# Reordering of the per-layer projection prologue across the tensor, scalar and vector engines

A Trainium2 kernel in raw Bass, reviewed for correctness before it was run.

## The reference

~~~python
import numpy as np
import jax
import jax.numpy as jnp
def _softmax(x, axis=-1):
    return jax.nn.softmax(x, axis=axis)
def _gelu(x):
    return jax.nn.gelu(x, approximate=True)
def _silu(x):
    return jax.nn.silu(x)
def _sigmoid(x):
    return jax.nn.sigmoid(x)
def _layernorm(x, axis=-1, eps=1e-5):
    m = jnp.mean(x, axis=axis, keepdims=True)
    v = jnp.var(x, axis=axis, keepdims=True)
    return (x - m) / jnp.sqrt(v + eps)
def _scatter_add(tgt, idx, src, axis=0):
    return tgt.at[idx].add(src)
def _segment_sum(src, seg, n):
    return jax.ops.segment_sum(src, seg, n)
kernel_name = 'mk_conv_seq_d2_conv_nchw256_57440d'
def setup_inputs(seed: int = 0):
    np.random.seed(seed)
    _w = jnp.asarray
    def _rec_inputs():
        import jax
        import jax.numpy as jnp
        _gk = jax.random.key(seed)
        x = -0.0002928 + 1 * jax.random.normal(jax.random.fold_in(_gk, 1), (4, 256, 64, 64), jnp.float32)
        return x
    x = _rec_inputs()
    def _L0_conv_setup():
        import jax, jax.numpy as jnp
        import numpy as np
        B, C, W, H = (4, 256, 64, 64)
        D = C // 8
        key = jax.random.key(seed)
        k1, k2, k3, k4, k5 = jax.random.split(key, 5)
        return {'x': jax.random.normal(k1, (B, C, W, H), dtype=jnp.float32), 'q_weight': jax.random.normal(k2, (D, C), dtype=jnp.float32) * 0.05, 'k_weight': jax.random.normal(k3, (D, C), dtype=jnp.float32) * 0.05, 'v_weight': jax.random.normal(k4, (C, C), dtype=jnp.float32) * 0.05, 'gamma': jax.random.normal(k5, (1,), dtype=jnp.float32)}
    _L0_conv_all = _L0_conv_setup()
    _L0_conv_in = {k: v for k, v in _L0_conv_all.items() if k in ('q_weight', 'k_weight', 'v_weight', 'gamma', )}
    del _L0_conv_all
    def _L1_conv_setup():
        import jax, jax.numpy as jnp
        import numpy as np
        key = jax.random.key(seed)
        ks = jax.random.split(key, 6)
        B, C, W, H = (4, 256, 64, 64)
        Ci = C // 8
        s = 0.05
        return {'x': jax.random.normal(ks[0], (B, C, W, H), dtype=jnp.float32), 'wf': jax.random.normal(ks[1], (Ci, C), dtype=jnp.float32) * s, 'bf': jnp.zeros((Ci,), dtype=jnp.float32), 'wg': jax.random.normal(ks[2], (Ci, C), dtype=jnp.float32) * s, 'bg': jnp.zeros((Ci,), dtype=jnp.float32), 'wh': jax.random.normal(ks[3], (Ci, C), dtype=jnp.float32) * s, 'bh': jnp.zeros((Ci,), dtype=jnp.float32), 'wv': jax.random.normal(ks[4], (C, Ci), dtype=jnp.float32) * s, 'bv': jnp.zeros((C,), dtype=jnp.float32), 'gamma': jax.random.normal(ks[5], (1,), dtype=jnp.float32) * 0.1}
    _L1_conv_all = _L1_conv_setup()
    _L1_conv_in = {k: v for k, v in _L1_conv_all.items() if k in ('wf', 'bf', 'wg', 'bg', 'wh', 'bh', 'wv', 'bv', 'gamma', )}
    del _L1_conv_all
    return {
        "x": x,
        "L0_conv_q_weight": _L0_conv_in["q_weight"],
        "L0_conv_k_weight": _L0_conv_in["k_weight"],
        "L0_conv_v_weight": _L0_conv_in["v_weight"],
        "L0_conv_gamma": _L0_conv_in["gamma"],
        "L1_conv_wf": _L1_conv_in["wf"],
        "L1_conv_bf": _L1_conv_in["bf"],
        "L1_conv_wg": _L1_conv_in["wg"],
        "L1_conv_bg": _L1_conv_in["bg"],
        "L1_conv_wh": _L1_conv_in["wh"],
        "L1_conv_bh": _L1_conv_in["bh"],
        "L1_conv_wv": _L1_conv_in["wv"],
        "L1_conv_bv": _L1_conv_in["bv"],
        "L1_conv_gamma": _L1_conv_in["gamma"],
    }
def reference(x, L0_conv_q_weight, L0_conv_k_weight, L0_conv_v_weight, L0_conv_gamma, L1_conv_wf, L1_conv_bf, L1_conv_wg, L1_conv_bg, L1_conv_wh, L1_conv_bh, L1_conv_wv, L1_conv_bv, L1_conv_gamma):
    import jax
    import jax.numpy as jnp
    def _L0_conv_ref(x, q_weight, k_weight, v_weight, gamma):
        import jax, jax.numpy as jnp
        import numpy as np
        B, C, W, H = (4, 256, 64, 64)
        D = C // 8
        b, c, w, h = x.shape
        n = w * h
        xf = x.reshape(b, c, n)
        q = jnp.einsum('dc,bcn->bdn', q_weight, xf)
        k = jnp.einsum('dc,bcn->bdn', k_weight, xf)
        v = jnp.einsum('oc,bcn->bon', v_weight, xf)
        energy = jnp.einsum('bdi,bdj->bij', q, k)
        attn = jax.nn.softmax(energy, axis=-1)
        out = jnp.einsum('bcj,bij->bci', v, attn)
        out = out.reshape(b, c, w, h)
        return gamma[0] * out + x
    def _L1_conv_ref(x, wf, bf, wg, bg, wh, bh, wv, bv, gamma):
        import jax, jax.numpy as jnp
        import numpy as np
        B, C, W, H = x.shape
        N = W * H
        xf = x.reshape(B, C, N)
        f = jnp.einsum('bcn,oc->bon', xf, wf) + bf[:, None]
        g = jnp.einsum('bcn,oc->bon', xf, wg) + bg[:, None]
        h = jnp.einsum('bcn,oc->bon', xf, wh) + bh[:, None]
        logits = jnp.einsum('bcq,bck->bqk', f, g)
        attn = jax.nn.softmax(logits, axis=-1)
        x0 = jnp.einsum('bck,bqk->bcq', h, attn)
        v = jnp.einsum('bcn,oc->bon', x0, wv) + bv[:, None]
        v = v.reshape(B, C, W, H)
        return v * gamma[0] + x
    def _gn(v, G=32, eps=1e-5):
        B_, C_, H_, W_ = v.shape
        g = v.reshape(B_, G, C_ // G, H_, W_)
        m = jnp.mean(g, axis=(2, 3, 4), keepdims=True)
        s = jnp.var(g, axis=(2, 3, 4), keepdims=True)
        return ((g - m) / jnp.sqrt(s + eps)).reshape(v.shape)
    def _ln_c(v, eps=1e-6):
        m = jnp.mean(v, axis=1, keepdims=True)
        s = jnp.var(v, axis=1, keepdims=True)
        return (v - m) / jnp.sqrt(s + eps)
    def _ln_t(v, eps=1e-5):
        m = jnp.mean(v, axis=-1, keepdims=True)
        s = jnp.var(v, axis=-1, keepdims=True)
        return (v - m) / jnp.sqrt(s + eps)
    def _to_tokens(v):
        B_, C_, H_, W_ = v.shape
        return v.reshape(B_, C_, H_ * W_).transpose(0, 2, 1)
    def _from_tokens(t, like):
        B_, C_, H_, W_ = like.shape
        return t.transpose(0, 2, 1).reshape(B_, C_, H_, W_)
    x = _L0_conv_ref(x, L0_conv_q_weight, L0_conv_k_weight, L0_conv_v_weight, L0_conv_gamma)
    x = _L1_conv_ref(x, L1_conv_wf, L1_conv_bf, L1_conv_wg, L1_conv_bg, L1_conv_wh, L1_conv_bh, L1_conv_wv, L1_conv_bv, L1_conv_gamma)
    return x
_drawn_inputs = setup_inputs
def setup_inputs(seed=0):
    import zlib
    import numpy as np
    out = dict(_drawn_inputs(seed))
    spreads = {'L1_conv_bf': (0.0, 0.8),
     'L1_conv_bg': (0.0, 0.8),
     'L1_conv_bh': (0.0, 0.8),
     'L1_conv_bv': (0.0, 0.8)}
    factors = {'L1_conv_wf': 6.906, 'L1_conv_wg': 6.792, 'L1_conv_wh': 6.804, 'L1_conv_wv': 6.628}
    for name, (base, spread) in spreads.items():
        noise = np.random.default_rng([zlib.crc32(name.encode()), seed]).standard_normal(out[name].shape)
        drawn = base * np.exp(spread * noise) if base else spread * noise
        out[name] = jnp.asarray(drawn.astype(out[name].dtype))
    for name, factor in factors.items():
        out[name] = (out[name] * factor).astype(out[name].dtype)
    return out
~~~

## The kernel before

This version passed the check below.

~~~python
from contextlib import ExitStack
import concourse.bass as bass
from concourse import mybir
F32 = mybir.dt.float32
F32R = mybir.dt.float32r
ALU = mybir.AluOpType
ACT = mybir.ActivationFunctionType
AX = mybir.AxisListType
P = 128
BATCH, C, N, D = 4, 256, 64 * 64, 32
CT = C // P
KT = N // P
QB = 512
NBLK = N // QB
SUB = QB // P
CHUNK = QB
NCH = N // CHUNK
STACK = 3 * D
MAXROW = STACK
KROWS = STACK + 2
HW = 2 * D + 1
L0_POOL = (5, 13, 21, 29)
L1_POOL = (4, 6, 9, 11, 13, 15, 17, 20, 22, 24, 26, 28, 31)
L1_FULL = (7, 14, 21, 25)
L1_HI_DVE = (30, 1)
RING = 8
E_RING = 4
PRIMED = RING
AHEAD = 5
SPLIT_AHEAD = 4
MXSTEPS = 23
LATE = 4
NMX = 3
HI = [["act" if j % 2 == 0 else "dve" for j in range(KT)],
      ["full" if j in L1_FULL else "dve" if j in L1_HI_DVE else "act" for j in range(KT)]]
LO = [["pool" if j in L0_POOL else "dve" for j in range(KT)],
      ["full" if j in L1_FULL else "pool" if j in L1_POOL else "dve" for j in range(KT)]]
COPY_HI = ["dve", "act"]
HI_STEPS = [2, 4]
LO_STEPS = [4, 2]
def count(kinds, kind, g, j):
    return g * kinds.count(kind) + sum(kinds[t % KT] == kind for t in range(j + 1))
def row_tiles(step):
    return [u for u in range(SUB * NCH) if u * MXSTEPS // (SUB * NCH) == step]
def last_row_step(s):
    return (NCH * s + NCH - 1) * MXSTEPS // (SUB * NCH)
def build(nc, x, wqk, wv, wh, wo, gamma, b_fg, b_h, b_o, out):
    nc.disable_value_cache = True
    with ExitStack() as ctx:
        def sb(name, shape, dt=F32):
            return ctx.enter_context(nc.sbuf_tensor(name, shape, dt))
        def bank(name):
            return ctx.enter_context(nc.psum_tensor(name, [P, QB], F32))
        def sem(name):
            return ctx.enter_context(nc.semaphore(name))
        def sems(name):
            return [sem(f"{name}{layer}") for layer in range(2)]
        x_sb = sb("x_sb", [P, CT, N])
        qs = sb("q_stack", [P, N], F32R)
        ks = sb("k_stack", [P, N], F32R)
        q_now = sb("q_now", [STACK, SUB, P], F32R)
        v_hi = sb("v_hi", [P, KT, C], F32R)
        v_lo = sb("v_lo", [P, KT, C], F32R)
        h_f = sb("h_f", [P, KT, D])
        h_st = sb("h_st", [P, KT, HW], F32R)
        h_full = sb("h_full", [P, len(L1_FULL), HW])
        e_t = sb("e_t", [P, E_RING, QB])
        e_full = sb("e_full", [P, 2, QB])
        p_hi = sb("p_hi", [P, RING, QB], F32R)
        p_lo = sb("p_lo", [P, RING, QB], F32R)
        r_all = sb("r_all", [P, QB])
        o_t = sb("o_t", [P, CT, QB])
        xs = sb("xs", [HW, QB])
        xt = sb("xt", [P, SUB, HW])
        xn = sb("xn", [P, SUB, D])
        x0n = sb("x0n", [D, QB])
        negmax = sb("negmax", [P, SUB, NCH])
        lpart = sb("lpart", [P, SUB, NCH])
        wgt = sb("wgt", [P, SUB, NCH])
        wl = sb("wl", [P, SUB, NCH])
        nm = sb("nm", [P, SUB])
        nm_cols = sb("nm_cols", [P, SUB, KROWS], F32R)
        lsum = sb("lsum", [P, SUB])
        linv = sb("linv", [P, SUB])
        r_col = sb("r_col", [P, SUB])
        l1inv = sb("l1inv", [P, SUB])
        l1r = sb("l1r", [P, SUB])
        ident = sb("ident", [P, P])
        wqk_sb = sb("wqk_sb", [P, 2, CT, 2 * D])
        wv_sb = sb("wv_sb", [P, CT, C])
        wh_sb = sb("wh_sb", [P, CT, D])
        wo_sb = sb("wo_sb", [D, C])
        gam = sb("gam", [P, 2])
        bqk = sb("bqk", [2 * D, 2])
        bh_sb = sb("bh_sb", [P, D])
        bo_sb = sb("bo_sb", [P, CT])
        gbo = sb("gbo", [P, CT])
        st = [bank("st0"), bank("st1")]
        mx = [bank(f"mx{i}") for i in range(NMX)]
        acc = [bank("acc0"), bank("acc1")]
        aux = bank("aux")
        w_in, zeroed, ident_ok, gbo_ok = sem("w_in"), sem("zeroed"), sem("ident_ok"), sem("gbo_ok")
        x_in, out_done = [sem(f"x_in{n}") for n in range(NBLK)], sem("out_done")
        qk_psum, qk_hi, qk_lo = sems("qk_psum"), sems("qk_hi"), sems("qk_lo")
        v_psum, v_hi_ok, v_ok = sems("v_psum"), sems("v_hi_ok"), sems("v_ok")
        hf_ok, full_ok = sem("hf_ok"), sem("full_ok")
        q_now_ok = sems("q_now_ok")
        rows_psum, rowmax_ok, rowsum_ok = sems("rows_psum"), sems("rowmax_ok"), sem("rowsum_ok")
        nm_step, nm_rowpsum, nm_rows = sems("nm_step"), sems("nm_rowpsum"), sems("nm_rows")
        wgt_ok, l_step = sem("wgt_ok"), sem("l_step")
        st_psum, exp_ok = sems("st_psum"), sems("exp_ok")
        hi_ok = [{e: sem(f"hi_{e}{n}") for e in ("act", "dve")} for n in range(2)]
        lo_ok = [{e: sem(f"lo_{e}{n}") for e in ("dve", "pool")} for n in range(2)]
        pv_done, acc0_done = sems("pv_done"), sem("acc0_done")
        r_psum, r_ok = sem("r_psum"), sem("r_ok")
        evac, y_ok = [sem("evac_c0"), sem("evac_c1")], sem("y_ok")
        xs_ok, xt_psum, xt_ok, ep_step = sem("xs_ok"), sem("xt_psum"), sem("xt_ok"), sem("ep_step")
        x0_psum, x0_ok, o_psum, o_ok = sem("x0_psum"), sem("x0_ok"), sem("o_psum"), sem("o_ok")
        block = ctx.enter_context(nc.Block())
        ZEROED = 6
        def cols(ib, at=0, n=QB):
            return bass.ds(ib * QB + at, n)
        def e_read(eng, g, j, layer):
            kind = LO[layer][j % KT]
            if kind != "full":
                eng.wait_ge(lo_ok[layer][kind], count(LO[layer], kind, g, j))
        def take_lo(eng, kind, g, j, layer, free):
            if LO[layer][j % KT] != kind:
                return
            by = HI[layer][j % KT]
            eng.wait_ge(hi_ok[layer][by], count(HI[layer], by, g, j))
            if free:
                eng.wait_ge(pv_done[layer], PRIMED + g * KT + j + 1 - RING)
            eng.tensor_tensor(p_lo[:, j % RING, :], e_t[:, j % E_RING, :], p_hi[:, j % RING, :].bitcast(F32),
                              ALU.subtract).then_inc(lo_ok[layer][kind], 1)
        def blocks(eng, body, first_differs):
            if first_differs:
                body(0, True, False)
            with_first = 1 if first_differs else 0
            with eng.Fori(with_first, NBLK - 1) as ib:
                body(ib, False, False)
            body(NBLK - 1, False, True)
        @block.sync
        def _(eng):
            eng.sem_inc(out_done, PRIMED)
            def load(b, n):
                at = slice(n * QB, (n + 1) * QB)
                eng.dma_start(x_sb[:, :, at], x[b].rearrange("(k p) n -> p k n", p=P)[:, :, at])\
                   .then_inc(x_in[n], 16)
            def store(b, ib):
                eng.wait_ge(o_ok, PRIMED + (b * NBLK + ib) * 2 + 2)
                eng.dma_start(out[b].rearrange("(k p) n -> p k n", p=P)[:, :, cols(ib)],
                              o_t[:, :, :]).then_inc(out_done, 16)
            for sbuf, dram in ((wqk_sb[:, :, :, :], wqk), (wv_sb[:, :, :], wv), (wh_sb[:, :, :], wh),
                               (wo_sb[:, :], wo), (gam[:, :], gamma), (bh_sb[:, :], b_h),
                               (bo_sb[:, :], b_o), (bqk[:, 1:2], b_fg)):
                eng.dma_start(sbuf, dram).then_inc(w_in, 16)
            for n in range(NBLK):
                load(0, n)
            for b in range(BATCH):
                for n in range(NBLK):
                    store(b, n)
                    if b < BATCH - 1:
                        load(b + 1, n)
            eng.wait_ge(out_done, PRIMED + 16 * BATCH * NBLK)
        @block.gpsimd
        def _(eng):
            eng.sem_inc(y_ok, PRIMED)
            eng.memset(ident[:, :], 0.0).then_inc(ident_ok, 1)
            eng.wait_ge(ident_ok, 1)
            eng.affine_select(out=ident[:, :], in_=ident[:, :], compare_op=ALU.not_equal, fill=1.0,
                              base=0, pattern=[[-1, P]], channel_multiplier=1).then_inc(ident_ok, 1)
            def fill(g, blk, s, layer):
                eng.wait_ge(rows_psum[layer], (g - 1) * SUB * NCH + NCH * (s + 1))
                eng.tensor_copy(q_now[:, s, :], qs[0:STACK, cols(blk, s * P, P)])\
                   .then_inc(q_now_ok[layer], 1)
            def residual(g, ib):
                for c in range(CT):
                    eng.wait_ge(evac[c], PRIMED + g + 1)
                    ins = eng.tensor_tensor(x_sb[:, c, cols(ib)], x_sb[:, c, cols(ib)], o_t[:, c, :], ALU.add)
                ins.then_inc(y_ok, 1)
            with eng.Fori(0, BATCH) as b:
                for layer in range(2):
                    g0 = b * NBLK
                    for j in range(SPLIT_AHEAD):
                        take_lo(eng, "pool", g0, j, layer, False)
                    def body(ib, fills, last):
                        g = g0 + ib
                        for j in range(KT):
                            if not last or j + SPLIT_AHEAD < KT:
                                take_lo(eng, "pool", g, j + SPLIT_AHEAD, layer, True)
                            for s in range(SUB):
                                if fills and j == last_row_step(s) + 1:
                                    fill(g + 2, ib + 2, s, layer)
                        if layer == 0:
                            residual(g, ib)
                    with eng.Fori(0, NBLK - 2) as ib:
                        body(ib, True, False)
                    body(NBLK - 2, False, False)
                    body(NBLK - 1, False, True)
        @block.tensor
        def _(eng):
            def project_qk(g0, n, layer):
                if n > 1:
                    eng.wait_ge(qk_lo[layer], LO_STEPS[layer] * (g0 + n - 1))
                for k in range(CT):
                    mm = eng.matmul(st[n % 2][0:2 * D, :], wqk_sb[:, layer, k, :],
                                    x_sb[:, k, n * QB:(n + 1) * QB], start=(k == 0), stop=(k == 1))
                mm.then_inc(qk_psum[layer], 1)
            def project_v(g0, pair):
                if pair >= 2:
                    eng.wait_ge(v_ok[0], 2 * g0 + pair - 1)
                for i in range(2):
                    t = 2 * pair + i
                    for k in range(CT):
                        mm = eng.matmul(acc[pair % 2][:, i * C:(i + 1) * C], x_sb[:, k, t * P:(t + 1) * P],
                                        wv_sb[:, k, :], start=(i == 0 and k == 0), stop=(i == 1 and k == 1),
                                        skip_group_check=True)
                mm.then_inc(v_psum[0], 1)
            def project_h(t):
                half, i = divmod(t, KT // 2)
                for k in range(CT):
                    mm = eng.matmul(acc[half][:, i * D:(i + 1) * D], x_sb[:, k, t * P:(t + 1) * P],
                                    wh_sb[:, k, :], start=(i == 0 and k == 0), stop=(i == KT // 2 - 1 and k == 1),
                                    skip_group_check=True)
                if i == KT // 2 - 1:
                    mm.then_inc(v_psum[1], 1)
            def rows(g, u, s, c, layer, free):
                if free:
                    used = rowsum_ok if layer == 0 else rowmax_ok[1]
                    before = u - NMX if u >= NMX else max(v for v in range(SUB * NCH) if v % NMX == u) - SUB * NCH
                    eng.wait_ge(used, g * SUB * NCH + before + 1)
                eng.matmul(mx[u % NMX][:, :], q_now[:, s, :], ks[0:STACK, c * CHUNK:(c + 1) * CHUNK],
                           start=True, stop=True).then_inc(rows_psum[layer], 1)
            def first_row(g, c, s, layer):
                if s == 0:
                    eng.wait_ge(qk_lo[layer], LO_STEPS[layer] * (g + c + 1))
                    if c == 0:
                        eng.wait_ge(q_now_ok[layer], g * SUB + SUB)
                rows(g, SUB * c + s, s, c, layer, SUB * c + s >= NMX)
            def max_rows(g, s, layer, groups):
                eng.wait_ge(nm_step[layer], 3 * (g * SUB + groups))
                return eng.transpose(aux[0:KROWS, s * P:(s + 1) * P], nm_cols[:, s, :].bitcast(F32), ident[:, :])
            def factor_rows(g):
                eng.wait_ge(l_step, 4 * (g * SUB + SUB))
                for s in range(SUB):
                    mm = eng.transpose(aux[:, s * P:(s + 1) * P], r_col[:, s:s + 1].to_broadcast([P, P]),
                                       ident[:, :])
                mm.then_inc(r_psum, 1)
            def scores_t(g, ib, j, layer, free):
                if j % KT == 0:
                    eng.wait_ge(nm_rows[layer], (g + j // KT) * SUB + SUB)
                if free:
                    eng.wait_ge(exp_ok[layer], g * KT + j - 1)
                eng.matmul(st[j % 2][:, :], ks[0:KROWS, (j % KT) * P:(j % KT + 1) * P],
                           qs[0:KROWS, cols(ib + j // KT)], start=True, stop=True).then_inc(st_psum[layer], 1)
            def sums0(g, j):
                eng.wait_ge(lo_ok[0][LO[0][j]], count(LO[0], LO[0][j], g, j))
                a, b = p_hi[:, j % RING, :], p_lo[:, j % RING, :]
                for c in range(CT):
                    hi, lo = v_hi[:, j, c * P:(c + 1) * P], v_lo[:, j, c * P:(c + 1) * P]
                    if j == 0:
                        eng.wait_ge(evac[c], PRIMED + g)
                    eng.matmul(acc[c][:, :], hi, a, start=(j == 0), stop=False)
                    eng.matmul(acc[c][:, :], lo, a, start=False, stop=False)
                    mm = eng.matmul(acc[c][:, :], hi, b, start=False, stop=(j == KT - 1))
                    if c == 0 and j == KT - 1:
                        mm.then_inc(acc0_done, 1)
                mm.then_inc(pv_done[0], 1)
            def sums1(g, j):
                kind = LO[1][j]
                if kind == "full":
                    eng.wait_ge(exp_ok[1], g * KT + j + 1)
                else:
                    eng.wait_ge(lo_ok[1][kind], count(LO[1], kind, g, j))
                if j == 0:
                    eng.wait_ge(xs_ok, PRIMED + g)
                if kind == "full":
                    terms = [(h_full[:, L1_FULL.index(j), :], e_full[:, L1_FULL.index(j) % 2, :])]
                else:
                    terms = [(h_st[:, j, :], p[:, j % RING, :]) for p in (p_hi, p_lo)]
                for n, (h, p) in enumerate(terms):
                    mm = eng.matmul(acc[0][0:HW, :], h, p, start=(j == 0 and n == 0),
                                    stop=(j == KT - 1 and n == len(terms) - 1))
                mm.then_inc(pv_done[1], 1)
            def turn_sums(g):
                eng.wait_ge(xs_ok, PRIMED + g + 1)
                for s in range(SUB):
                    mm = eng.transpose(aux[:, s * HW:(s + 1) * HW], xs[:, s * P:(s + 1) * P], ident[0:HW, 0:HW])
                mm.then_inc(xt_psum, 1)
            def turn_back(g):
                eng.wait_ge(ep_step, 4 * g + 4)
                for s in range(SUB):
                    mm = eng.transpose(aux[0:D, s * P:(s + 1) * P], xn[:, s, :], ident[:, :])
                mm.then_inc(x0_psum, 1)
            def widen(g):
                eng.wait_ge(x0_ok, g + 1)
                for c, to in enumerate((acc[1], aux)):
                    eng.matmul(to[:, :], wo_sb[:, c * P:(c + 1) * P], x0n[:, :], start=True, stop=True)\
                       .then_inc(o_psum, 1)
            for done in pv_done:
                eng.sem_inc(done, PRIMED)
            eng.wait_ge(w_in, 16 * 8)
            eng.wait_ge(ident_ok, 2)
            eng.wait_ge(zeroed, ZEROED)
            with eng.Fori(0, BATCH) as b:
                for layer in range(2):
                    g0 = b * NBLK
                    for n in range(NBLK):
                        if layer == 0:
                            eng.wait_ge(x_in[n], 16 * (b + 1))
                        else:
                            eng.wait_ge(y_ok, PRIMED + g0 + n + 1)
                        for s in range(SUB):
                            if n:
                                first_row(g0, n - 1, s, layer)
                            if s < 2:
                                continue
                            if s == 2:
                                project_qk(g0, n, layer)
                            if layer == 0:
                                if n == 0 and s == 3:
                                    eng.wait_ge(o_ok, PRIMED + 2 * g0)
                                project_v(g0, 2 * n + s - 2)
                            else:
                                if s == 2 and n % (NBLK // 2) == 0:
                                    eng.wait_ge(evac[2 * n // NBLK], PRIMED + g0 + NBLK)
                                for t in range(2):
                                    project_h(4 * n + 2 * (s - 2) + t)
                    for s in range(SUB):
                        first_row(g0, NBLK - 1, s, layer)
                    for s in range(SUB):
                        mm = max_rows(g0, s, layer, SUB)
                    mm.then_inc(nm_rowpsum[layer], SUB)
                    for j in range(AHEAD):
                        if j == AHEAD - 1:
                            eng.wait_ge(v_ok[layer], 2 * g0 + 2 * NBLK if layer == 0 else 2 * b + 2)
                            if layer == 1:
                                eng.wait_ge(full_ok, len(L1_FULL) * (b + 1))
                        scores_t(g0, 0, j, layer, j >= 2)
                    def body(ib, first, last):
                        g = g0 + ib
                        for j in range(KT):
                            if not last or j + AHEAD < KT:
                                scores_t(g, ib, j + AHEAD, layer, True)
                            if not last:
                                for u in row_tiles(j):
                                    if u % NCH == 0:
                                        eng.wait_ge(q_now_ok[layer], (g + 1) * SUB + u // NCH + 1)
                                    rows(g + 1, u, u // NCH, u % NCH, layer, True)
                                for s in range(SUB):
                                    if j == last_row_step(s) + LATE:
                                        if s:
                                            eng.wait_ge(nm_rows[layer], (g + 1) * SUB + s)
                                        elif layer == 0:
                                            eng.wait_ge(r_ok, PRIMED + g + 1)
                                        elif not first:
                                            eng.wait_ge(x0_ok, g)
                                        if layer == 1 and s == 1 and not first:
                                            eng.wait_ge(o_ok, PRIMED + 2 * g)
                                        max_rows(g + 1, s, layer, s + 1).then_inc(nm_rowpsum[layer], 1)
                            if layer == 0:
                                if j == 2:
                                    factor_rows(g)
                                sums0(g, j)
                            else:
                                if not first and j == 2:
                                    turn_sums(g - 1)
                                if not first and j == 7:
                                    turn_back(g - 1)
                                if not first and j == 11:
                                    if not last:
                                        eng.wait_ge(nm_rows[1], (g + 1) * SUB + 1)
                                    widen(g - 1)
                                sums1(g, j)
                    blocks(eng, body, layer == 1)
                    if layer == 1:
                        turn_sums(g0 + NBLK - 1)
                        turn_back(g0 + NBLK - 1)
                        widen(g0 + NBLK - 1)
        @block.scalar
        def _(eng):
            def stack_hi(g0, n, layer):
                for r, (to, places) in enumerate(((qs, (0, 2)), (ks, (0, 1)))):
                    for i, at in enumerate(places if COPY_HI[layer] == "act" else places[:1]):
                        if i == 0 and r == 0:
                            eng.wait_ge(qk_psum[layer], g0 + n + 1)
                        eng.activation(to[at * D:(at + 1) * D, n * QB:(n + 1) * QB],
                                       st[n % 2][r * D:(r + 1) * D, :], ACT.Identity,
                                       bias=bqk[r * D:(r + 1) * D, layer:layer + 1]).then_inc(qk_hi[layer], 1)
            def first_queries(g, blk, layer):
                if blk == 0:
                    eng.wait_ge(qk_lo[layer], LO_STEPS[layer] * g + LO_STEPS[layer] // 2)
                else:
                    eng.wait_ge(rows_psum[layer], (g + 1) * SUB * NCH)
                eng.activation(q_now[:, :, :], qs[0:STACK, blk * QB:(blk + 1) * QB].bitcast(F32), ACT.Copy)\
                   .then_inc(q_now_ok[layer], SUB)
            def rowsum(g, u, s, c):
                eng.wait_ge(rowmax_ok[0], g * SUB * NCH + u + 1)
                eng.activation(mx[u % NMX][:, :], mx[u % NMX][:, :], ACT.Exp, bias=negmax[:, s, c:c + 1],
                               accum_out=lpart[:, s, c:c + 1]).then_inc(rowsum_ok, 1)
            def weights(g, s, first):
                eng.wait_ge(nm_step[0], 3 * g * SUB + (SUB if first else 3 * s + 1))
                eng.activation(wgt[:, s, :], negmax[:, s, :], ACT.Exp, scale=-1.0,
                               bias=nm[:, s:s + 1]).then_inc(wgt_ok, 1)
            def put_max_rows(g, blk, s, n, layer):
                eng.wait_ge(nm_rowpsum[layer], g * SUB + s + n)
                eng.activation(qs[MAXROW:KROWS, cols(blk, s * P, n * P)], aux[MAXROW:KROWS, s * P:(s + n) * P],
                               ACT.Copy).then_inc(nm_rows[layer], n)
            def exps(g, j, layer, free):
                eng.wait_ge(st_psum[layer], g * KT + j + 1)
                to = e_t[:, j % E_RING, :]
                if LO[layer][j % KT] == "full":
                    i = L1_FULL.index(j)
                    if i >= 2:
                        eng.wait_ge(pv_done[1], PRIMED + g * KT + L1_FULL[i - 2] + 1)
                    to = e_full[:, i % 2, :]
                elif free:
                    e_read(eng, g, j - E_RING, layer)
                eng.activation(to, st[j % 2][:, :], ACT.Exp).then_inc(exp_ok[layer], 1)
            def hi(g, j, layer, free):
                if HI[layer][j % KT] != "act":
                    return
                eng.wait_ge(exp_ok[layer], g * KT + j + 1)
                if free:
                    eng.wait_ge(pv_done[layer], PRIMED + g * KT + j + 1 - RING)
                eng.activation(p_hi[:, j % RING, :], e_t[:, j % E_RING, :], ACT.Copy)\
                   .then_inc(hi_ok[layer]["act"], 1)
            def put_factors(g):
                eng.wait_ge(r_psum, g + 1)
                eng.wait_ge(evac[1], PRIMED + g)
                eng.activation(r_all[:, :], aux[:, :], ACT.Copy).then_inc(r_ok, 1)
            for done in (r_ok, xs_ok):
                eng.sem_inc(done, PRIMED)
            def h_hi(b, half):
                t = slice(half * KT // 2, (half + 1) * KT // 2)
                eng.wait_ge(hf_ok, 2 * b + half + 1)
                eng.activation(h_st[:, t, 0:D], h_f[:, t, :], ACT.Copy).then_inc(v_hi_ok[1], 1)
            eng.wait_ge(w_in, 16 * 8)
            eng.wait_ge(zeroed, ZEROED)
            with eng.Fori(0, BATCH) as b:
                for layer in range(2):
                    g0 = b * NBLK
                    for n in range(NBLK):
                        for s in range(SUB):
                            if n and layer == 0:
                                rowsum(g0, SUB * (n - 1) + s, s, n - 1)
                            if s == 2:
                                stack_hi(g0, n, layer)
                                if n == 0:
                                    first_queries(g0, 0, layer)
                            if layer == 0 and s >= 2:
                                pair = 2 * n + s - 2
                                eng.wait_ge(v_psum[0], 2 * g0 + pair + 1)
                                eng.activation(v_hi[:, 2 * pair:2 * pair + 2, :], acc[pair % 2][:, :], ACT.Copy)\
                                   .then_inc(v_hi_ok[0], 1)
                        if layer == 1 and n == NBLK - 1:
                            h_hi(b, 0)
                    if layer == 0:
                        for s in range(SUB):
                            rowsum(g0, SUB * (NBLK - 1) + s, s, NBLK - 1)
                        for s in range(SUB):
                            weights(g0, s, True)
                    else:
                        h_hi(b, 1)
                    first_queries(g0, 1, layer)
                    put_max_rows(g0, 0, 0, SUB, layer)
                    for j in range(AHEAD):
                        exps(g0, j, layer, j >= E_RING)
                        if j >= AHEAD - SPLIT_AHEAD:
                            hi(g0, j - AHEAD + SPLIT_AHEAD, layer, False)
                    def body(ib, first, last):
                        g = g0 + ib
                        for j in range(KT):
                            if not last or j + AHEAD < KT:
                                exps(g, j + AHEAD, layer, True)
                            if not last or j + SPLIT_AHEAD < KT:
                                hi(g, j + SPLIT_AHEAD, layer, True)
                            if not last:
                                if layer == 0:
                                    for u in row_tiles(j):
                                        rowsum(g + 1, u, u // NCH, u % NCH)
                                        if u % NCH == NCH - 1:
                                            weights(g + 1, u // NCH, False)
                                for s in range(SUB):
                                    if j == last_row_step(s) + LATE:
                                        put_max_rows(g + 1, ib + 1, s, 1, layer)
                            if layer == 0 and j == 3:
                                put_factors(g)
                            if layer == 1 and not first and j == 3:
                                take_turned(g - 1)
                            if layer == 1 and not first and j == 7:
                                take_back(g - 1)
                        if layer == 1:
                            eng.wait_ge(pv_done[1], PRIMED + g * KT + KT)
                            eng.activation(xs[:, :], acc[0][0:HW, :], ACT.Copy).then_inc(xs_ok, 1)
                    def take_turned(g):
                        eng.wait_ge(xt_psum, g + 1)
                        eng.activation(xt[:, :, :], aux[:, 0:SUB * HW], ACT.Copy).then_inc(xt_ok, 1)
                    def take_back(g):
                        eng.wait_ge(x0_psum, g + 1)
                        eng.activation(x0n[:, :], aux[0:D, :], ACT.Copy).then_inc(x0_ok, 1)
                    blocks(eng, body, layer == 1)
                    if layer == 1:
                        take_turned(g0 + NBLK - 1)
                        take_back(g0 + NBLK - 1)
        @block.vector
        def _(eng):
            def stack_lo(g0, n, layer):
                cut, steps = slice(n * QB, (n + 1) * QB), HI_STEPS[layer]
                for r, (to, lo, copy) in enumerate(((qs, 1, 2), (ks, 2, 1))):
                    eng.wait_ge(qk_hi[layer], steps * (g0 + n) + steps // 2 * (r + 1))
                    here = slice(r * D, (r + 1) * D)
                    eng.scalar_tensor_tensor(to[lo * D:(lo + 1) * D, cut], st[n % 2][here, :],
                                             bqk[here, layer:layer + 1], to[0:D, cut].bitcast(F32),
                                             ALU.add, ALU.subtract).then_inc(qk_lo[layer], 1)
                    if COPY_HI[layer] == "dve":
                        eng.tensor_copy(to[copy * D:(copy + 1) * D, cut], to[0:D, cut].bitcast(F32))\
                           .then_inc(qk_lo[layer], 1)
            def rowmax(g, u, s, c, layer):
                eng.wait_ge(rows_psum[layer], g * SUB * NCH + u + 1)
                eng.tensor_reduce(negmax[:, s, c:c + 1], mx[u % NMX][:, :], AX.X, ALU.max, negate=True)\
                   .then_inc(rowmax_ok[layer], 1)
            def maximum(g, s, n, parts, layer):
                to, done = slice(s, s + n), 3 * (g * SUB + s)
                eng.wait_ge(rowmax_ok[layer], g * SUB * NCH + parts)
                eng.tensor_reduce(nm[:, to], negmax[:, to, :], AX.X, ALU.min).then_inc(nm_step[layer], n)
                eng.wait_ge(nm_step[layer], done + n)
                whole = nm[:, to].rearrange("p (s a) -> p s a", a=1)
                hi, lo = nm_cols[:, to, MAXROW:MAXROW + 1], nm_cols[:, to, MAXROW + 1:KROWS]
                eng.tensor_copy(hi, whole).then_inc(nm_step[layer], n)
                eng.wait_ge(nm_step[layer], done + 2 * n)
                eng.tensor_tensor(lo, whole, hi.bitcast(F32), ALU.subtract).then_inc(nm_step[layer], n)
            def factor(g, s, n, free):
                to, done = slice(s, s + n), 4 * (g * SUB + s)
                eng.wait_ge(wgt_ok, g * SUB + s + n)
                eng.tensor_tensor(wl[:, to, :], wgt[:, to, :], lpart[:, to, :], ALU.mult).then_inc(l_step, n)
                eng.wait_ge(l_step, done + n)
                eng.tensor_reduce(lsum[:, to], wl[:, to, :], AX.X, ALU.add).then_inc(l_step, n)
                eng.wait_ge(l_step, done + 2 * n)
                eng.reciprocal(linv[:, to], lsum[:, to]).then_inc(l_step, n)
                eng.wait_ge(l_step, done + 3 * n)
                if free:
                    eng.wait_ge(r_psum, g)
                eng.tensor_scalar(r_col[:, to], linv[:, to], gam[:, 0:1], None, ALU.mult)\
                   .then_inc(l_step, n)
            def split(g, j, layer, free):
                if HI[layer][j % KT] == "dve":
                    eng.wait_ge(exp_ok[layer], g * KT + j + 1)
                    if free:
                        eng.wait_ge(pv_done[layer], PRIMED + g * KT + j + 1 - RING)
                    eng.tensor_copy(p_hi[:, j % RING, :], e_t[:, j % E_RING, :]).then_inc(hi_ok[layer]["dve"], 1)
                take_lo(eng, "dve", g, j, layer, free)
            def take_sums(g):
                eng.wait_ge(r_ok, PRIMED + g + 1)
                for c in range(CT):
                    if c == 0:
                        eng.wait_ge(acc0_done, g + 1)
                        eng.wait_ge(y_ok, PRIMED + g)
                    else:
                        eng.wait_ge(pv_done[0], PRIMED + g * KT + KT)
                    eng.tensor_tensor(o_t[:, c, :], acc[c][:, :], r_all[:, :], ALU.mult).then_inc(evac[c], 1)
            def normalise(g):
                eng.wait_ge(xt_ok, g + 1)
                eng.reciprocal(l1inv[:, :], xt[:, :, 2 * D:HW]).then_inc(ep_step, 1)
                eng.tensor_tensor(xt[:, :, 0:D], xt[:, :, 0:D], xt[:, :, D:2 * D], ALU.add).then_inc(ep_step, 1)
                eng.wait_ge(ep_step, 4 * g + 2)
                eng.tensor_scalar(l1r[:, :], l1inv[:, :], gam[:, 1:2], None, ALU.mult).then_inc(ep_step, 1)
                eng.wait_ge(ep_step, 4 * g + 3)
                eng.tensor_tensor(xn[:, :, :], xt[:, :, 0:D],
                                  l1r[:, :].rearrange("p (s a) -> p s a", a=1).to_broadcast([P, SUB, D]),
                                  ALU.mult).then_inc(ep_step, 1)
            def finish(g, ib):
                eng.wait_ge(out_done, PRIMED + 16 * g)
                for c, at in enumerate((acc[1], aux)):
                    eng.wait_ge(o_psum, 2 * g + c + 1)
                    eng.scalar_tensor_tensor(o_t[:, c, :], at[:, :], gbo[:, c:c + 1], x_sb[:, c, cols(ib)],
                                             ALU.add, ALU.add).then_inc(o_ok, 1)
            for done in (*evac, o_ok):
                eng.sem_inc(done, PRIMED)
            eng.memset(bqk[:, 0:1], 0.0).then_inc(zeroed, 1)
            eng.memset(ks[MAXROW:KROWS, :].bitcast(F32), 1.0).then_inc(zeroed, 1)
            eng.memset(h_st[:, :, 2 * D:HW].bitcast(F32), 1.0).then_inc(zeroed, 1)
            eng.memset(nm_cols[:, :, :].bitcast(F32), 0.0).then_inc(zeroed, 1)
            eng.memset(h_full[:, :, D:2 * D], 0.0).then_inc(zeroed, 1)
            eng.memset(h_full[:, :, 2 * D:HW], 1.0).then_inc(zeroed, 1)
            eng.wait_ge(w_in, 16 * 8)
            eng.wait_ge(zeroed, ZEROED)
            def h_whole(b, half):
                t = slice(half * KT // 2, (half + 1) * KT // 2)
                eng.wait_ge(v_psum[1], 2 * b + half + 1)
                eng.tensor_tensor(h_f[:, t, :], acc[half][:, :].rearrange("p (t d) -> p t d", d=D),
                                  bh_sb[:, :].rearrange("p (a d) -> p a d", a=1).to_broadcast([P, KT // 2, D]),
                                  ALU.add).then_inc(hf_ok, 1)
            def h_lo(b, half):
                t = slice(half * KT // 2, (half + 1) * KT // 2)
                eng.wait_ge(v_hi_ok[1], 2 * b + half + 1)
                eng.tensor_tensor(h_st[:, t, D:2 * D], h_f[:, t, :], h_st[:, t, 0:D].bitcast(F32),
                                  ALU.subtract).then_inc(v_ok[1], 1)
                for i, tile in enumerate(L1_FULL):
                    if tile // (KT // 2) == half:
                        eng.tensor_copy(h_full[:, i, 0:D], h_f[:, tile, :]).then_inc(full_ok, 1)
            eng.tensor_scalar(gbo[:, :], bo_sb[:, :], gam[:, 1:2], None, ALU.mult).then_inc(gbo_ok, 1)
            eng.wait_ge(gbo_ok, 1)
            with eng.Fori(0, BATCH) as b:
                for layer in range(2):
                    g0 = b * NBLK
                    for n in range(NBLK):
                        for s in range(SUB):
                            if n:
                                rowmax(g0, SUB * (n - 1) + s, s, n - 1, layer)
                            if s == 2:
                                stack_lo(g0, n, layer)
                            if layer == 0 and s >= 2:
                                pair = 2 * n + s - 2
                                t = slice(2 * pair, 2 * pair + 2)
                                eng.wait_ge(v_hi_ok[0], 2 * g0 + pair + 1)
                                eng.tensor_tensor(v_lo[:, t, :], acc[pair % 2][:, :].rearrange("p (t c) -> p t c", t=2),
                                                  v_hi[:, t, :].bitcast(F32), ALU.subtract).then_inc(v_ok[0], 1)
                        if layer == 1 and n == NBLK // 2:
                            h_whole(b, 0)
                    for s in range(SUB):
                        rowmax(g0, SUB * (NBLK - 1) + s, s, NBLK - 1, layer)
                    maximum(g0, 0, SUB, SUB * NCH, layer)
                    if layer == 0:
                        factor(g0, 0, SUB, False)
                    else:
                        h_whole(b, 1)
                        h_lo(b, 0)
                        h_lo(b, 1)
                    for j in range(SPLIT_AHEAD):
                        split(g0, j, layer, False)
                    def body(ib, first, last):
                        g = g0 + ib
                        for j in range(KT):
                            if not last:
                                for u in row_tiles(j):
                                    s, c = divmod(u, NCH)
                                    rowmax(g + 1, u, s, c, layer)
                                    if c == NCH - 1:
                                        maximum(g + 1, s, 1, u + 1, layer)
                                if layer == 0:
                                    for s in range(SUB):
                                        if j == last_row_step(s) + LATE:
                                            factor(g + 1, s, 1, True)
                            if not last or j + SPLIT_AHEAD < KT:
                                split(g, j + SPLIT_AHEAD, layer, True)
                            if layer == 1 and not first and j == 4:
                                normalise(g - 1)
                            if layer == 1 and not first and j == 12:
                                finish(g - 1, ib - 1)
                        if layer == 0:
                            take_sums(g)
                    blocks(eng, body, layer == 1)
                    if layer == 1:
                        normalise(g0 + NBLK - 1)
                        finish(g0 + NBLK - 1, NBLK - 1)
def kernel(x, L0_conv_q_weight, L0_conv_k_weight, L0_conv_v_weight, L0_conv_gamma,
           L1_conv_wf, L1_conv_bf, L1_conv_wg, L1_conv_bg, L1_conv_wh, L1_conv_bh,
           L1_conv_wv, L1_conv_bv, L1_conv_gamma):
    import numpy as np
    from concourse import bacc
    from concourse.bass_utils import run_bass_kernel_spmd
    x = np.asarray(x)
    by_channel = lambda w: np.asarray(w).T.reshape(CT, P, -1)
    wqk = np.stack([np.concatenate([by_channel(q), by_channel(k)], axis=2)
                    for q, k in ((L0_conv_q_weight, L0_conv_k_weight), (L1_conv_wf, L1_conv_wg))])
    row = lambda v: np.broadcast_to(np.asarray(v), (P, np.asarray(v).size))
    arrays = {
        "x": x.reshape(BATCH, C, N),
        "wqk": wqk.transpose(2, 0, 1, 3),
        "wv": by_channel(L0_conv_v_weight).transpose(1, 0, 2),
        "wh": by_channel(L1_conv_wh).transpose(1, 0, 2),
        "wo": np.asarray(L1_conv_wv).T,
        "gamma": np.concatenate([row(L0_conv_gamma), row(L1_conv_gamma)], axis=1),
        "b_fg": np.concatenate([np.asarray(L1_conv_bf), np.asarray(L1_conv_bg)])[:, None],
        "b_h": row(L1_conv_bh),
        "b_o": np.asarray(L1_conv_bv).reshape(CT, P).T,
    }
    arrays = {f"in_{n}": np.ascontiguousarray(a) for n, a in arrays.items()}
    nc = bacc.Bacc("TRN2", target_bir_lowering=False, num_devices=1)
    args = [nc.dram_tensor(n, a.shape, mybir.dt.from_np(a.dtype), kind="ExternalInput").ap()
            for n, a in arrays.items()]
    out = nc.dram_tensor("out", (BATCH, C, N), F32, kind="ExternalOutput").ap()
    build(nc, *args, out)
    r = run_bass_kernel_spmd(nc, [arrays], core_ids=[0])
    return r.results[0]["out"].reshape(x.shape)
~~~

## The change

The opening phase of each layer projects queries, keys and values block by block and computes the first query block's row maxima as soon as each key block is ready. The change issues each block's query/key projection at the top of the block. It then alternates one 128-column value (or h) projection with one row tile of the previous block, so the tensor engine has independent work while the other engines drain PSUM. The scalar and vector streams are rearranged to the same rhythm: query/key splitting comes first, and value splitting follows each finished pair. The arithmetic is meant to stay as it was.

~~~diff
--- before.py
+++ after.py
@@ -206,18 +206,18 @@
                 for k in range(CT):
                     mm = eng.matmul(st[n % 2][0:2 * D, :], wqk_sb[:, layer, k, :],
                                     x_sb[:, k, n * QB:(n + 1) * QB], start=(k == 0), stop=(k == 1))
                 mm.then_inc(qk_psum[layer], 1)
-            def project_v(g0, pair):
-                if pair >= 2:
+            def project_v(g0, t):
+                pair, i = divmod(t, 2)
+                if pair >= 2 and i == 0:
                     eng.wait_ge(v_ok[0], 2 * g0 + pair - 1)
-                for i in range(2):
-                    t = 2 * pair + i
-                    for k in range(CT):
-                        mm = eng.matmul(acc[pair % 2][:, i * C:(i + 1) * C], x_sb[:, k, t * P:(t + 1) * P],
-                                        wv_sb[:, k, :], start=(i == 0 and k == 0), stop=(i == 1 and k == 1),
-                                        skip_group_check=True)
-                mm.then_inc(v_psum[0], 1)
+                for k in range(CT):
+                    mm = eng.matmul(acc[pair % 2][:, i * C:(i + 1) * C], x_sb[:, k, t * P:(t + 1) * P],
+                                    wv_sb[:, k, :], start=(i == 0 and k == 0), stop=(i == 1 and k == 1),
+                                    skip_group_check=True)
+                if i == 1:
+                    mm.then_inc(v_psum[0], 1)
             def project_h(t):
                 half, i = divmod(t, KT // 2)
                 for k in range(CT):
                     mm = eng.matmul(acc[half][:, i * D:(i + 1) * D], x_sb[:, k, t * P:(t + 1) * P],
@@ -310,24 +310,21 @@
                         if layer == 0:
                             eng.wait_ge(x_in[n], 16 * (b + 1))
                         else:
                             eng.wait_ge(y_ok, PRIMED + g0 + n + 1)
+                        project_qk(g0, n, layer)
                         for s in range(SUB):
+                            t = SUB * n + s
+                            if layer == 0:
+                                if t == 2:
+                                    eng.wait_ge(o_ok, PRIMED + 2 * g0)
+                                project_v(g0, t)
+                            else:
+                                if t % (KT // 2) == 0:
+                                    eng.wait_ge(evac[2 * t // KT], PRIMED + g0 + NBLK)
+                                project_h(t)
                             if n:
                                 first_row(g0, n - 1, s, layer)
-                            if s < 2:
-                                continue
-                            if s == 2:
-                                project_qk(g0, n, layer)
-                            if layer == 0:
-                                if n == 0 and s == 3:
-                                    eng.wait_ge(o_ok, PRIMED + 2 * g0)
-                                project_v(g0, 2 * n + s - 2)
-                            else:
-                                if s == 2 and n % (NBLK // 2) == 0:
-                                    eng.wait_ge(evac[2 * n // NBLK], PRIMED + g0 + NBLK)
-                                for t in range(2):
-                                    project_h(4 * n + 2 * (s - 2) + t)
                     for s in range(SUB):
                         first_row(g0, NBLK - 1, s, layer)
                     for s in range(SUB):
                         mm = max_rows(g0, s, layer, SUB)
@@ -441,20 +438,20 @@
             with eng.Fori(0, BATCH) as b:
                 for layer in range(2):
                     g0 = b * NBLK
                     for n in range(NBLK):
-                        for s in range(SUB):
-                            if n and layer == 0:
-                                rowsum(g0, SUB * (n - 1) + s, s, n - 1)
-                            if s == 2:
-                                stack_hi(g0, n, layer)
-                                if n == 0:
-                                    first_queries(g0, 0, layer)
-                            if layer == 0 and s >= 2:
-                                pair = 2 * n + s - 2
-                                eng.wait_ge(v_psum[0], 2 * g0 + pair + 1)
-                                eng.activation(v_hi[:, 2 * pair:2 * pair + 2, :], acc[pair % 2][:, :], ACT.Copy)\
-                                   .then_inc(v_hi_ok[0], 1)
+                        stack_hi(g0, n, layer)
+                        if n == 0:
+                            first_queries(g0, 0, layer)
+                        if layer == 0:
+                            for s in range(SUB):
+                                if s % 2 == 1:
+                                    pair = 2 * n + s // 2
+                                    eng.wait_ge(v_psum[0], 2 * g0 + pair + 1)
+                                    eng.activation(v_hi[:, 2 * pair:2 * pair + 2, :], acc[pair % 2][:, :], ACT.Copy)\
+                                       .then_inc(v_hi_ok[0], 1)
+                                if n:
+                                    rowsum(g0, SUB * (n - 1) + s, s, n - 1)
                         if layer == 1 and n == NBLK - 1:
                             h_hi(b, 0)
                     if layer == 0:
                         for s in range(SUB):
@@ -505,19 +502,18 @@
                         take_turned(g0 + NBLK - 1)
                         take_back(g0 + NBLK - 1)
         @block.vector
         def _(eng):
-            def stack_lo(g0, n, layer):
-                cut, steps = slice(n * QB, (n + 1) * QB), HI_STEPS[layer]
-                for r, (to, lo, copy) in enumerate(((qs, 1, 2), (ks, 2, 1))):
-                    eng.wait_ge(qk_hi[layer], steps * (g0 + n) + steps // 2 * (r + 1))
-                    here = slice(r * D, (r + 1) * D)
-                    eng.scalar_tensor_tensor(to[lo * D:(lo + 1) * D, cut], st[n % 2][here, :],
-                                             bqk[here, layer:layer + 1], to[0:D, cut].bitcast(F32),
-                                             ALU.add, ALU.subtract).then_inc(qk_lo[layer], 1)
-                    if COPY_HI[layer] == "dve":
-                        eng.tensor_copy(to[copy * D:(copy + 1) * D, cut], to[0:D, cut].bitcast(F32))\
-                           .then_inc(qk_lo[layer], 1)
+            def stack_lo(g0, n, r, layer):
+                to, lo, copy = ((qs, 1, 2), (ks, 2, 1))[r]
+                cut, steps, here = slice(n * QB, (n + 1) * QB), HI_STEPS[layer], slice(r * D, (r + 1) * D)
+                eng.wait_ge(qk_hi[layer], steps * (g0 + n) + steps // 2 * (r + 1))
+                eng.scalar_tensor_tensor(to[lo * D:(lo + 1) * D, cut], st[n % 2][here, :],
+                                         bqk[here, layer:layer + 1], to[0:D, cut].bitcast(F32),
+                                         ALU.add, ALU.subtract).then_inc(qk_lo[layer], 1)
+                if COPY_HI[layer] == "dve":
+                    eng.tensor_copy(to[copy * D:(copy + 1) * D, cut], to[0:D, cut].bitcast(F32))\
+                       .then_inc(qk_lo[layer], 1)
             def rowmax(g, u, s, c, layer):
                 eng.wait_ge(rows_psum[layer], g * SUB * NCH + u + 1)
                 eng.tensor_reduce(negmax[:, s, c:c + 1], mx[u % NMX][:, :], AX.X, ALU.max, negate=True)\
                    .then_inc(rowmax_ok[layer], 1)
@@ -606,14 +602,14 @@
                 for layer in range(2):
                     g0 = b * NBLK
                     for n in range(NBLK):
                         for s in range(SUB):
+                            if s < 2:
+                                stack_lo(g0, n, s, layer)
                             if n:
                                 rowmax(g0, SUB * (n - 1) + s, s, n - 1, layer)
-                            if s == 2:
-                                stack_lo(g0, n, layer)
-                            if layer == 0 and s >= 2:
-                                pair = 2 * n + s - 2
+                            if layer == 0 and s % 2 == 1:
+                                pair = 2 * n + s // 2
                                 t = slice(2 * pair, 2 * pair + 2)
                                 eng.wait_ge(v_hi_ok[0], 2 * g0 + pair + 1)
                                 eng.tensor_tensor(v_lo[:, t, :], acc[pair % 2][:, :].rearrange("p (t c) -> p t c", t=2),
                                                   v_hi[:, t, :].bitcast(F32), ALU.subtract).then_inc(v_ok[0], 1)
~~~

## The check

The check is the build for the chip, then a run in the instruction-level simulator with its race detector on. The run must end, and the outputs must be finite and agree with the reference within bounds. The ways it can end:

A. it passes
B. a data race: two accesses to the same memory (SBUF, PSUM or DRAM) that nothing orders, a PSUM bank conflict among them
C. a semaphore race: a wait that different increments can meet, or an increment or clear that is not ordered with a wait and can change what the wait sees
D. deadlock or hang: instructions wait on each other for ever, whether the build finds the cycle, the simulator stops, or the run times out
E. NaN or inf turns up in an output or on the way
F. wrong values: finite, but they differ from the reference by more than the check allows
G. a read of memory that was never written or still holds another tile's data, or an access out of bounds
H. the build refuses the kernel: no space, an operand or instruction that the hardware rules do not allow, or a check of the builder such as low-precision accumulation
I. the chip stops the program with an error

## The review, before the run

Only the `for n in range(NBLK)` prologue changes. The risks are therefore circular waits between the new instruction orders, PSUM banks reused too early, and semaphore counts.

**`st[n % 2]`.** `project_qk(n)` now precedes `first_row(n-1, …)`, so it no longer inherits that function's wait. Its own `wait_ge(qk_lo[layer], LO_STEPS[layer] * (g0 + n - 1))` covers every lo step of block n-2, the bank's previous user. The second lo step waits for all of that block's hi steps (2 in layer 0, 4 in layer 1), so scalar reads are covered too. For n = 0 and 1 the last users are the previous layer's exps. The tensor engine has already waited past those through `lo_ok` or `exp_ok` in `sums0`/`sums1`. DVE on rows 0:32 beside ACT on rows 32:64 of one bank existed before, with the same waits.

**`acc` in layer 0.** Pair p waits for `v_ok[0] >= 2*g0 + p - 1` at `i == 0`, which means pair p-2 is fully read. The `i == 1` half follows on the same engine. `v_psum` is incremented once per pair, on the last matmul. A row matmul now falls between the halves, but it writes an `mx` bank. The second half has `start=False`. The Trainium skill's PSUM page says a starting matmul clears the written bits of the whole bank over its quadrants, so the second half's columns overwrite rather than add. `t == 2` is the first use of `acc[1]`, so the `o_ok` wait still precedes it. `acc[0]` was released by `xs_ok` in `turn_sums`.

**`acc` in layer 1.** t = 0 gives `evac[0]` and t = 16 gives `evac[1]`, both at `PRIMED + g0 + NBLK`, as before. `project_h` already kept its group open across other matmuls. Half 0 ends at t = 15 in n = 3, before `h_whole(b, 0)` needs it after n = 4.

**Indices.** Odd s gives pairs 2n and 2n+1 on both ACT and DVE. t = 4n+s stays inside block n, which `x_in[n]` or `y_ok` guards. `stack_lo(g0, n, s, layer)` matches its new signature, with r = 0, 1. It adds 4 per block to `qk_lo[0]` and 2 to `qk_lo[1]`.

**Deadlock, layer 0, n = 0.** ACT runs both hi steps, then `first_queries` waits for `qk_lo >= 4g+2`. DVE meets this with `stack_lo(…, 0)` before touching any value pair. DVE then does r = 1 and waits for `v_hi_ok`, which ACT reaches next.

**Deadlock, layer 0, n = 1.** PE runs qk1, v4, u0, v5, u1, v6, u2, v7, u3. v4 needs pair 0 and v6 needs pair 1, both finished in n = 0. u3 needs rowsum 0, which ACT runs right after `stack_hi(1)`, once DVE has done `stack_lo(1, 0)` and rowmax 0.

**Deadlock, general n.**
- Row u = 4(n-1) needs rowsum 4(n-2)+1, from the previous trip.
- The row at s = 3 needs only the rowsum at s = 0 of the same trip.
- `first_row` at s = 0 needs both lo steps of block n-1, which DVE finished in trip n-1.
- ACT's pair at s = 1 needs t = 4n+1, and PE issues that before the row of s = 1.

Every wait points to earlier work.

**Deadlock, layer 1.** The same argument holds with `rowmax_ok[1]` in place of `rowsum_ok`. ACT then has only hi steps and `first_queries`, with `h_hi` at n = 7.

**Other buffers.** `ks` and `qs` writes for block n touch columns disjoint from the rows of block n-1. `q_now` is still written after `qk_lo` and read after `q_now_ok`. Each `mx` bank is still released by rowsum or rowmax. `v_hi` and `v_lo` keep their waits. Each semaphore involved except `q_now_ok`, which the scalar engine and GpSimd both raise as before, has one incrementing engine after priming. No dtype, memory size or initialisation changes, and every operation computes the same values.

The least trusted place is the split `project_v`, with its wait only on the first half and its open group. The trace closes it.

Chances: A 93%, B 2%, C 1%, D 2%, E 0.3%, F 0.7%, G 0.4%, H 0.5%, I 0.1%.

Forecast: A

## The result

The version passed the check.

## Which parts matter

Each of these was run through the same check:

- the change without its part at lines 210 to 219 (from `def project_v(g0, pair):`) of the kernel before: was refused by the build ("IndexError: slice (Some(4096), Some(4224), None) for dimension 2 is out of range [0, 4096] for [128, 2, 4096] /   line 681, in kernel: build(nc, *args, out) /   line 201, in build: @block.tensor")
- the change without its part at lines 445 to 456 (from `for s in range(SUB):`) of the kernel before: deadlocked ("DeadlockException: Deadlock detected! / simulate(): machine quiescent with 11 timeline(s) still parked — deadlock: /   core 0 I-14612: parked on SemWait { wait: SyncWait { sync_type: semaphore, id: 115, ant_name: Some("qk_hi0"), wait_mode: sem_ge_reg, wait_value: None, wait_reg: Some("DVE_tmp_14609") }, receive_overhead_ns: 7 }")

## Why

The change moves work inside the `for n in range(NBLK)` prologue on three engines, so it stands or falls on wait orders that must agree with one another. The arithmetic is the same.

**Scalar against vector.** A run decides this place. In trip n of layer 0 the vector engine now does `stack_lo(g0, n, s, layer)` before `rowmax(...)` at s = 0. The scalar engine does `stack_hi(g0, n, layer)` first and reaches `rowsum(...)` later in the trip. Rowsum needs the rowmax, the rowmax follows the lo step, and the lo step needs the hi step, which the scalar engine has already issued.

With the scalar part left in its old form, the run stopped with a wait parked on `qk_hi0` under a `DVE_tmp` register. The code gives the place in the first batch:

- After n = 0, `qk_hi[0]` stands at 2.
- At n = 1, s = 0, the vector engine meets `stack_lo` first. It waits for `steps * (g0 + n) + steps // 2 * (r + 1)` = 2 + 1 = 3, with `rowmax` of u = 0 behind it.
- The old scalar order meets `rowsum` of u = 0 first. It waits for `rowmax_ok[0]` >= 1, with `stack_hi` for n = 1 behind it at s = 2.

Each engine holds what the other waits for. The printed message does not give the wait value; the trip is counted from the code.

**`project_v` by tile.** It now takes t from 0 to 31 and derives the pair with `divmod(t, 2)`. With the old body and the new call, t was read as a pair. Pair 16 would start at tile 32, column 4096, and the build refused slice 4096 to 4224. That run shows that caller and body must change together. It does not test the split accumulation.

**The split group.** Only the first matmul of a pair has `start=(i == 0 and k == 0)`, and `if i == 1:` raises `v_psum[0]` once per pair. From n = 1 on, a row matmul falls between the halves, but it writes an `mx` bank. The Trainium skill, "PSUM — Partial Sum Buffer", says that a first matmul clears the written bits of its whole bank over the quadrants it writes. The second half therefore finds clear bits and overwrites, and a start flag there is not needed. Without `if i == 1:`, `v_psum` would rise twice per pair and the scalar engine could read a half-written bank (not run).

**`acc` reuse.** Pair p waits on `v_ok[0]` for pair p-2 at its first half. The vector engine finishes that pair in the previous trip. `t == 2` is pair 1, the first user of `acc[1]`, so the `o_ok` wait still stands before it. In layer 1, t = 0 and t = 16 select `evac[0]` and `evac[1]`, as before.

**`st[n % 2]`.** In the old order, `project_qk(n)` came after `first_row(n - 1, ...)` had waited for all lo steps of block n-1. Now it comes before, and its own `eng.wait_ge(qk_lo[layer], LO_STEPS[layer] * (g0 + n - 1))` covers block n-2, the bank's last user. For n > 1 the tensor engine has already waited for the same value in trip n-1, in `first_row(g0, n - 2, 0, layer)`, so by the code this wait repeats an order that already holds.

**`mx`.** In layer 0, row 4(n-1)+3 needs rowsum 4(n-1) of the same trip. For their `mx` banks, the rows before it need no rowsum later than those of the previous trip. The scalar engine reaches that rowsum right after `stack_hi`, so the chain does not close on itself.

No run shows the tensor loop or the vector part left out alone, or whether the new order is faster.

## On a chip

The pass does not show the timing on a chip, where `stack_lo` for queries may read partitions 0 to 31 of an `st` bank while `stack_hi` reads 32 to 63; the Trainium skill, "PSUM — Partial Sum Buffer", reports different quadrants of one bank as clean. The unchanged `scalar_tensor_tensor` takes `bqk` from partition 32 and `to` from partition 0 when r = 1; the Trainium skill, "VectorE: DVE Perf Modes", says the compiler back end refuses SBUF inputs with unequal start partitions there. The build shown accepted it, and no chip run is shown.

## The review in hindsight

The review forecast A and was right. The deciding step was the trace of n = 1: "u3 needs rowsum 0, which ACT runs right after `stack_hi(1)`, once DVE has done `stack_lo(1, 0)` and rowmax 0." That sentence names the order which the run with the old scalar part breaks, and that run deadlocked with a wait on `qk_hi0`. The review also saw that `project_qk` "no longer inherits that function's wait" and checked that the explicit `qk_lo` wait covers the bank's last user; it did not note that `first_row` for block n-2 had already waited for the same value.

Its choice of the least trusted place, the split `project_v`, is less well supported. Leaving that part out gave only an index error from the changed argument, so that run says nothing about its open group. The tighter coupling shown was the order of the scalar stream against the vector stream, which the review traced but did not single out.

## What to carry to other kernels

When instruction order changes on several engines at once, write each engine's order for the first trips side by side and follow every wait to its increment. Moving one stream while another keeps its old order can close a cycle, as it did here when only the scalar part was left unchanged. When a helper's argument changes meaning, work out its largest index under the new call; here the old body with the new argument ran off the end of the tensor.
